# A change to a kernel

A Trainium2 kernel in raw Bass. Each change is traced through the code before it is run; then its result is given, and at the end why.

## The inputs

From the reference program:

~~~python
kernel_name = 'mk_decoder_preln_d2_seqx_r4_d52c7d'
~~~

The reference program's inputs, by name, type and shape:

~~~text
x: float32 [2, 1024, 256]
ctx_1024: float32 [2, 64, 256]
L0_attn_Wq: float32 [256, 1024]
L0_attn_Wkv: float32 [256, 2048]
L0_attn_Wo: float32 [1024, 256]
L0_attn_bo: float32 [256]
L0_attn_rel_emb: float32 [32, 16]
L0_xattn_Wq: float32 [256, 512]
L0_xattn_Wk: float32 [256, 512]
L0_xattn_Wv: float32 [256, 512]
L0_xattn_Wo: float32 [512, 256]
L0_xattn_bo: float32 [256]
L0_ffn_norm_weight: float32 [256]
L0_ffn_gate_weight: bfloat16 [8, 256]
L0_ffn_gate_bias: bfloat16 [8]
L0_ffn_mlp1_weight: bfloat16 [8, 512, 256]
L0_ffn_mlp1_bias: bfloat16 [8, 512]
L0_ffn_mlp2_weight: bfloat16 [8, 256, 256]
L0_ffn_mlp2_bias: bfloat16 [8, 256]
L1_attn_la_wqs: float32 [16, 256, 64]
L1_attn_la_wks: float32 [16, 256, 64]
L1_attn_la_wvs: float32 [16, 256, 64]
L1_attn_la_pw: float32 [1024, 256]
L1_attn_la_pb: float32 [256]
L1_attn_la_g: float32 [256]
L1_attn_la_b: float32 [256]
L1_attn_lf_w1: float32 [256, 1024]
L1_attn_lf_b1: float32 [1024]
L1_attn_lf_w2: float32 [1024, 256]
L1_attn_lf_b2: float32 [256]
L1_attn_lf_g: float32 [256]
L1_attn_lf_b: float32 [256]
L1_attn_sa_wqs: float32 [16, 256, 64]
L1_attn_sa_wks: float32 [16, 256, 64]
L1_attn_sa_wvs: float32 [16, 256, 64]
L1_attn_sa_pw: float32 [1024, 256]
L1_attn_sa_pb: float32 [256]
L1_attn_sa_g: float32 [256]
L1_attn_sa_b: float32 [256]
L1_attn_pf_w1: float32 [256, 1024]
L1_attn_pf_b1: float32 [1024]
L1_attn_pf_w2: float32 [1024, 256]
L1_attn_pf_b2: float32 [256]
L1_attn_pf_g: float32 [256]
L1_attn_pf_b: float32 [256]
L1_xattn_W_qa: float32 [8, 256, 256]
L1_xattn_b_qa: float32 [8, 256]
L1_xattn_W_ka: float32 [8, 256, 256]
L1_xattn_b_ka: float32 [8, 256]
L1_xattn_W_va: float32 [8, 256, 256]
L1_xattn_b_va: float32 [8, 256]
L1_xattn_W_qt: float32 [8, 256, 256]
L1_xattn_b_qt: float32 [8, 256]
L1_xattn_W_kt: float32 [8, 256, 256]
L1_xattn_b_kt: float32 [8, 256]
L1_xattn_W_vt: float32 [8, 256, 256]
L1_xattn_b_vt: float32 [8, 256]
L1_xattn_W_o: float32 [8, 256, 256]
L1_xattn_b_o: float32 [8, 256]
L1_xattn_W_ffn: float32 [8, 256, 256]
L1_xattn_b_ffn: float32 [8, 256]
L1_xattn_gamma: float32 [8, 256]
L1_xattn_beta: float32 [8, 256]
L1_xattn_gating_factor: float32 [8]
L1_ffn_Wg: float32 [256, 8]
L1_ffn_A: float32 [8, 256, 16]
L1_ffn_B: float32 [8, 16, 256]
~~~

## The kernel

This version passes the check below. Parts that the changes do not touch are left out, as marked.

~~~python
import math
from contextlib import ExitStack, contextmanager
import numpy as np
import concourse.bass as bass
from concourse import mybir
F32 = mybir.dt.float32
F32R = mybir.dt.float32r
BF16 = mybir.dt.bfloat16
ALU = mybir.AluOpType
ACT = mybir.ActivationFunctionType
AX = mybir.AxisListType
P = 128
D = 256
KC = D // P
B, T = 2, 1024
# ... lines 16 to 20 left out
CP = PT * P
# ... lines 22 to 24 left out
H0, DH = 16, 64
# ... lines 26 to 31 left out
SEG = 32
FF = 1024
EH, EHD = 8, 32
# ... lines 35 to 49 left out
class Banks:
    def __init__(self, sig, banks, units):
        self.sig, self.banks, self.units = sig, banks, units
        self.at = {u: i for i, u in enumerate(units)}
    def __call__(self, stage, n):
        return self.banks[self.at[stage, n] % len(self.banks)]
    def take(self, pe, stage, n):
        i = self.at[stage, n]
# ... lines 58 to 69 left out
def turn(nc, sig):
    with nc.Block() as block:
        yield block
    sig.clear()
def spread(ap, n):
    return ap.unsqueeze(2).broadcast_to([ap.shape[0], ap.shape[1], n])
def over_tiles(ap, n):
    return ap.unsqueeze(1).broadcast_to([ap.shape[0], n, ap.shape[1]])
def norm_buffers(sb, name, tiles=PT):
    return sb(f"{name}_st", [P, tiles, 6]), sb(f"{name}_mv", [P, tiles, 2]), sb(f"{name}_rs", [P, tiles])
def norm_stats(v, sig, ln, s, x, buffers):
    st, mv, _ = buffers
# ... lines 82 to 91 left out
    _, mv, rs = buffers
# ... lines 93 to 99 left out
def norm_apply(v, sig, ln, s, x, out, buffers):
    _, mv, rs = buffers
    v.wait_ge(sig(f"{ln}_rstd"), s + 1)
    for t in range(rs.shape[1]):
        v.tensor_scalar(out[:, t, :], x[:, t, :], mv[:, t, 0:1], rs[:, t:t + 1],
                        ALU.subtract, ALU.mult).then_inc(sig(f"{ln}_h"), 1)
# ... lines 106 to 109 left out
def part_columns(pe, sig, banks, stage, n, rows, ident, dt=F32):
    bank = banks.take(pe, stage, n)
    if dt != F32:
        bank = bank.bitcast(dt)
    for k in range(KC):
        for t in range(PT):
            last = pe.transpose(bank[:, (k * PT + t) * P:(k * PT + t + 1) * P], rows[:, t, k * P:(k + 1) * P], ident[:, :])
# ... lines 117 to 119 left out
        bank = banks.take(pe, stage, s * (count // 2) + u)
# ... lines 121 to 126 left out
def part_rows(pe, sig, banks, stage, n, cols, weight, pieces, width=D):
    bank = banks.take(pe, stage, n)
# ... lines 129 to 138 left out
        bank = banks.take(pe, stage, s * (count // 2) + u)
# ... lines 140 to 147 left out
    bank = banks.take(pe, stage, n)
# ... lines 149 to 153 left out
def top_two(v, sig, name, chain, logits, rev, w):
# ... lines 155 to 158 left out
    chain(v.tensor_tensor(eq[:, :, :], eq[:, :, :], revb, ALU.mult))
    chain(v.tensor_reduce(mark[:, :], eq[:, :, :], AX.X, ALU.max))
    chain(v.tensor_tensor(one[:, :, :], revb, spread(mark[:, :], E0), ALU.is_equal))
    chain(v.scalar_tensor_tensor(rest[:, :, :], one[:, :, :], -HUGE, logits[:, :, :], ALU.mult, ALU.add))
# ... lines 163 to 165 left out
def top_two_weights(v, sig, name, chain, rev, w, combine, s, made=False):
# ... lines 167 to 169 left out
    chain(v.tensor_tensor(eq[:, :, :], eq[:, :, :], revb, ALU.mult))
# ... lines 171 to 174 left out
    if not made:
        chain(v.tensor_scalar(first, w["e"][:, :], 1.0, None, ALU.add))
        chain(v.reciprocal(first, first))
        chain(v.tensor_tensor(second, first, w["e"][:, :], ALU.mult))
    chain(v.tensor_tensor(one[:, :, :], one[:, :, :], spread(first, E0), ALU.mult))
    chain(v.tensor_tensor(two[:, :, :], two[:, :, :], spread(second, E0), ALU.mult))
# ... lines 181 to 194 left out
def prepare(nc, A, S, K, psum, hT, raw, W):
    ident, identb, mhalf = K["ident"], K["identb"], K["mhalf"]
    with ExitStack() as ctx:
        sig = Signals(nc, ctx, "s")
        def sb(name, shape, dt=F32):
            return ctx.enter_context(nc.sbuf_tensor(f"s_{name}", shape, dt))
# ... lines 201 to 217 left out
        with nc.Block() as block:
            @block.sync
            def _(sp):
                for c in range(NCH):
                    sp.dma_start(x[:, c, :, :], A["x_rev"][c * CH:(c + 1) * CH, :].rearrange("(t p) d -> p t d", p=P)).then_inc(sig(f"ld_x{c}"), 16)
                sp.wait_ge(sig("table_out"), 4)
                sp.dma_start(S["table"][:, :], table[:, :]).then_inc(sig("st"), 16)
                sp.wait_ge(sig("zeroed"), 3)
                for wn in range(B * WIN):
                    sp.dma_start(S["vb"][wn, :, :], zero[:, :]).then_inc(sig("st_zero"), 16)
                sp.wait_ge(sig("st_zero"), 16 * B * WIN)
                sp.wait_ge(sig("bv_out"), 1)
                for hd in range(XH):
                    dst = S["vb"].rearrange("w (h k) n -> h w k n", h=XH)[hd, :, :, hd * DH:(hd + 1) * DH]
                    sp.dma_start(dst, vrow[:, hd * DH:(hd + 1) * DH]).then_inc(sig("st"), 16)
                sp.wait_ge(sig("kb_out"), 2)
                sp.dma_start(S["kb"].rearrange("w p n -> p w n"),
                             kb[:, :, :, :].rearrange("p w h k -> p w (h k)")).then_inc(sig("st"), 16)
                sp.wait_ge(sig("ek_out"), 2 * 4)
                sp.dma_start(S["ek"].rearrange("b p n -> p b n"),
                             ek[:, :, :, :, :].rearrange("p b s m k -> p b (s m k)")).then_inc(sig("st"), 16)
                sp.wait_ge(sig("ev_out"), 1)
                sp.dma_start(S["ev"].rearrange("b p n -> p b n"), ev[:, :, :]).then_inc(sig("st"), 16)
                sp.wait_ge(sig("st"), 16 * (1 + XH + 3))
            @block.gpsimd
            def _(g):
                def rstd(c):
                    norm_rstd(g, sig, f"n{c}", 0, norms[c], mhalf)
                g.memset(mhalf[:, :], -0.5).then_inc(sig("half"), 1)
                g.wait_ge(sig("half"), 1)
                rstd(0)
                g.memset(kb[:, :, :, :], 0.0).then_inc(sig("zeroed"), 1)
                rstd(1)
                g.wait_ge(sig("ld_b"), 16 * 4)
                for b in range(B):
                    g.tensor_tensor(hc[:, :, b * NKEY:(b + 1) * NKEY], ctxT[:, :, b * NKEY:(b + 1) * NKEY],
                                    pe_[:, :, :], ALU.add).then_inc(sig("hc"), 1)
                rstd(2)
                g.memset(ek[:, :, :, :, :], 0.0).then_inc(sig("zeroed"), 1)
                rstd(3)
                g.memset(zero[:, :], 0.0).then_inc(sig("zeroed"), 1)
            @block.scalar
            def _(a):
                for dst, src in ((emb[:, :], A["rel_emb"]), (hot[:, :], A["hot"])):
                    a.dma_start(dst, src).then_inc(sig("ld_table"), 16)
                for name in ("ident", "eye", "rev"):
                    a.dma_start(K[name][:, :], A[name]).then_inc(sig("ld_k"), 16)
                for dst, src in ((ctxT[:, :, :], A["ctxT"]), (pe_[:, :, :], A["posT"]),
                                 (wk[:, :, :], A["b_wk"]), (wv[:, :, :], A["b_wv"])):
                    a.dma_start(dst, src).then_inc(sig("ld_b"), 16)
                for dst, src in ((we[:, :, :, :], A["e_wk"]), (be[:, :, :], A["e_bk"]), (wev[:, :, :, :], A["e_wv"]),
                                 (bev[:, :], A["e_bv"]), (cs[:, :, :], A["e_kcs"]), (gate[:, :], A["e_gate"])):
                    a.dma_start(dst, src).then_inc(sig("ld_e"), 16)
                a.dma_start(raw[:, :, :].rearrange("p k n -> p (k n)"), A["a_wqkv"][0, :, :]).then_inc(sig("ld_raw"), 16)
                for c in range(4):
                    a.wait_ge(sig("table_ps"), c + 1)
                    a.activation(table[:, c * 512:(c + 1) * 512], psum[0:H0, c, :], ACT.Copy).then_inc(sig("table_out"), 1)
                a.wait_ge(sig("ld_e"), 16 * 6)
                a.activation(gate[:, :], gate[:, :], ACT.Sigmoid).then_inc(sig("gate"), 1)
                a.wait_ge(sig("zeroed"), 3)
                a.wait_ge(sig("bk_ps"), 1)
                for hd in range(2):
                    for hp in range(4):
                        keys = psum[hd * DH:(hd + 1) * DH, 4, hp * P:(hp + 1) * P].rearrange("p (w k) -> p w k", k=WK)
                        last = a.activation(kb[hd * DH:(hd + 1) * DH, :, hp, hd * WK:(hd + 1) * WK], keys, ACT.Copy)
                    last.then_inc(sig("kb_out"), 1)
                a.wait_ge(sig("ld_raw"), 16)
                a.activation(W[:, 0, :, :], raw[:, :, :], ACT.Copy).then_inc(sig("w_hi"), 1)
                for u, (c, k) in enumerate(units):
                    a.wait_ge(sig("hT_ps"), u + 1)
                    a.activation(hT[0][:, k, c * CH:(c + 1) * CH], psum[:, empty[u][0], :], ACT.Copy).then_inc(sig("hT_hi"), 1)
            @block.tensor
            def _(pe):
# ... lines 291 to 321 left out
                for u, (c, k) in enumerate(units):
# ... lines 323 to 325 left out
                    for t in range(NT):
                        last = pe.transpose(psum[:, bank, t * P:(t + 1) * P], h[:, c, t, k * P:(k + 1) * P], ident[:, :])
                    last.then_inc(sig("hT_ps"), 1)
            @block.vector
            def _(v):
# ... lines 331 to 338 left out
                v.tensor_copy(identb[:, :], ident[:, :])
# ... lines 340 to 343 left out
                chain(v.tensor_scalar(gate[:, :], gate[:, :], EHD ** -0.5, None, ALU.mult))
                for s in range(2):
                    v.wait_ge(sig("ek_ps"), s + 1)
                    for m in range(KC):
                        i = 2 * s + m
                        for sw, dst in ((0, t1), (1, t2)):
                            chain(v.scalar_tensor_tensor(dst[:, i, :], psum[:, 6 + s, (sw * KC + m) * P:(sw * KC + m + 1) * P],
                                                         be[:, 2 * s + sw, m:m + 1], cs[:, sw, :], ALU.add, ALU.mult))
                        chain(v.tensor_tensor(t1[:, i, :], t1[:, i, :], t2[:, i, :], ALU.add))
                        chain(v.tensor_scalar(t1[:, i, :], t1[:, i, :], gate[:, 0:1] if s else EHD ** -0.5, None, ALU.mult))
                    for hd in range(4):
                        rows = slice(hd * EHD, (hd + 1) * EHD)
                        for b in range(B):
                            last = v.tensor_copy(ek[rows, b, s, :, hd * NKEY:(hd + 1) * NKEY],
                                                 t1[rows, 2 * s:2 * s + 2, b * NKEY:(b + 1) * NKEY])
# ... lines 359 to 369 left out
def self_attention(nc, A, S, K, psum):
    ident = K["ident"]
    with ExitStack() as ctx:
        def sb(name, shape, dt=F32):
            return ctx.enter_context(nc.sbuf_tensor(f"a_{name}", shape, dt))
        hT = [sb("hT_hi", [P, KC, N], F32R), sb("hT_lo", [P, KC, N], F32R)]
        raws = [sb(f"raw{r}", [P, KC, 3 * P]) for r in range(2)]
        Ws = [sb(f"W{r}", [P, 2, KC, 3 * P], F32R) for r in range(2)]
        prepare(nc, A, S, K, psum, hT, raws[0], Ws[0])
        KT = T // P
        GQ = 2 * P
        QH, QL, KH, KL = (sb(n, [P, B, T], F32R) for n in ("QH", "QL", "KH", "KL"))
        V = sb("V", [P, B, KT, P])
        strip = sb("strip", [P, 2, 2, STRIP])
        RING, SUMS = 4, 12
# ... lines 385 to 391 stand in the diff
        NI, NG = len(tiles), len(tiles) // 2
        parts = [("k", 0), ("k", 1), ("q", 0), ("q", 1)] + [("v", c) for c in range(KT // 2)]
        NU = len(parts)
        ACT_V = NU - 4
        units = [(pair, b, what, c) for pair, b in blocks for what, c in parts]
        bank_p, bank_o = psum[:, 7, :], psum[:, 6, :]
        def unit_bank(u):
# ... lines 399 to 404 stand in the diff
            return pT[:, n // 2 % 2, hl, 4 * j:4 * j + 4, (qt % 2) * P:(qt % 2 + 1) * P]
        sig = Signals(nc, ctx, "a")
        with turn(nc, sig) as block:
            @block.sync
            def _(sp):
                def load_strips(pair):
                    for hl in range(2):
                        row = S["table"][pair * 2 + hl:pair * 2 + hl + 1, :]
                        sp.dma_start(strip[:, pair % 2, hl, :],
                                     bass.AP(row.tensor, row.offset, [[1, P], [1, STRIP]])).then_inc(sig(f"ld_strip{pair % 2}"), 16)
                def load_raw(pair):
                    sp.dma_start(raws[pair % 2][:, :, :].rearrange("p k n -> p (k n)"),
                                 A["a_wqkv"][pair, :, :]).then_inc(sig(f"ld_raw{pair % 2}"), 16)
                load_strips(0)
                load_raw(1)
                load_strips(1)
                for g in range(NG):
                    pair, b, qt = tiles[2 * g]
                    sp.wait_ge(sig("o_out"), g + 1)
                    sp.dma_start(S["oT"][pair, :, b * T + qt * P:b * T + qt * P + GQ], o[:, g % 2, :]).then_inc(sig(f"st{g % 2}"), 16)
                    if g % 8 == 2 and pair + 2 < HP:
                        sp.wait_ge(sig("w_lo"), pair + 1)
                        load_raw(pair + 2)
                    if g % 8 == 7 and pair + 2 < HP:
                        sp.wait_ge(sig("biased"), 4 * (g + 1))
                        load_strips(pair + 2)
                for r in range(2):
                    sp.wait_ge(sig(f"st{r}"), 16 * NG // 2)
            @block.tensor
            def _(pe):
                def scores(n):
                    _, b, qt = tiles[n]
                    if n % KT == 0:
                        pe.wait_ge(sig("proj_out"), NU * (n // KT) + 4)
                    if n:
                        pe.wait_ge(sig("biased"), 2 * n)
                    q = slice(qt * P, (qt + 1) * P)
                    for c in range(2):
                        k = slice(c * CH, (c + 1) * CH)
                        for i, (qq, kk) in enumerate(((QH, KH), (QL, KH), (QH, KL))):
                            for hl in range(2):
                                rows = slice(hl * DH, (hl + 1) * DH)
                                last = pe.matmul(scores_banks(hl)[:, c, :], qq[rows, b, q], kk[rows, b, k],
                                                 start=i == 0, stop=i == 2)
                                if c == 1 and i == 2:
# ... lines 450 to 456 stand in the diff
                        for k in range(4):
                            kt = 4 * j + k
                            last = pe.transpose(psum[:, 4 + j, k * P:(k + 1) * P], sm[:, st % RING, kt * P:(kt + 1) * P], ident[:, :])
                        last.then_inc(sig("p_ps"), 1)
                def values(g, half):
                    _, b, _ = tiles[2 * g]
                    if half == 0:
# ... lines 464 to 483 stand in the diff
                    bank, W = unit_bank(u), Ws[pair % 2]
                    if u >= NU:
                        pe.wait_ge(sig("proj_out"), u)
                    if u % (2 * NU) == 0 and pair:
                        pe.wait_ge(sig("w_lo"), pair)
                    terms = passes(KC)
                    tok = slice(b * T + c * CH, b * T + (c + 1) * CH)
                    if what in "qk":
# ... lines 492 to 507 left out
                for n in range(NI):
                    if n + 1 < NI:
# ... lines 510 to 512 left out
                        values(n // 2 - 1, n % 2)
                    transposed(n, 1)
                    if NU + n < len(units):
                        project(NU + n)
                values(NG - 1, 0)
                values(NG - 1, 1)
            @block.scalar
            def _(a):
                def exps(st):
# ... lines 522 to 538 stand in the diff
                    a.wait_ge(sig("proj_ps"), u + 1)
                    if what == "k":
                        if u % NU == 0 and u >= 2 * NU:
                            a.wait_ge(sig("scores"), 2 * KT * (u // NU - 1))
                        last = a.activation(KH[:, b, c * CH:(c + 1) * CH], bank, ACT.Copy)
                    elif what == "q":
                        last = a.activation(QH[:, b, (1 - c) * CH:(2 - c) * CH], bank[:, ::-1], ACT.Copy, scale=-DH ** -0.5)
                    else:
                        if u % NU == ACT_V and u >= 2 * NU:
                            a.wait_ge(sig("o_ps"), KT // 2 * (u // NU - 1))
                        last = a.activation(V[:, b, 2 * c:2 * c + 2, :], bank.rearrange("p (t s n) -> p t s n", t=2, s=2)[:, :, 0, :], ACT.Copy)
                    last.then_inc(sig("proj_hi"), 1)
                def split(pair):
                    a.wait_ge(sig(f"ld_raw{pair % 2}"), 16 * ((pair + 1) // 2))
                    if pair > 1:
                        a.wait_ge(sig("proj_ps"), 2 * NU * (pair - 1))
                    a.activation(Ws[pair % 2][:, 0, :, :], raws[pair % 2][:, :, :], ACT.Copy).then_inc(sig("w_hi"), 1)
                for u in range(NU):
                    project(u)
                exps(0)
# ... lines 559 to 565 stand in the diff
                    emptied(2 * n + 1)
                    if n + 1 < NI:
                        exps(2 * n + 3)
                    if NU + n < len(units):
# ... lines 570 to 577 stand in the diff
                    n, hl = st // 2, st % 2
                    pair, b, qt = tiles[n]
                    if st >= RING:
                        v.wait_ge(sig("p_ps"), 2 * (st - RING + 1))
                    v.wait_ge(sig("scores"), st + 1)
                    if n % (2 * KT) == 0:
                        v.wait_ge(sig(f"ld_strip{pair % 2}"), 32 * (pair // 2 + 1))
                    at = st % SUMS
                    v.tensor_tensor_reduce(out=sm[:, st % RING, :], in0=scores_banks(hl).rearrange("p c n -> p (c n)"),
                                           in1=strip[:, pair % 2, hl, qt * P:qt * P + T],
                                           scale=1.0, scalar=HUGE, op0=ALU.add, op1=ALU.min,
                                           accum_out=mn[:, at:at + 1]).then_inc(sig("biased"), 1)
# ... lines 590 to 604 stand in the diff
                    v.wait_ge(sig("proj_hi"), u + 1)
                    if what == "k":
                        tok = slice(c * CH, (c + 1) * CH)
                        last = v.tensor_tensor(KL[:, b, tok], bank, KH[:, b, tok].bitcast(F32), ALU.subtract)
                    elif what == "q":
                        tok = slice((1 - c) * CH, (2 - c) * CH)
                        last = v.scalar_tensor_tensor(QL[:, b, tok], bank[:, ::-1], -DH ** -0.5, QH[:, b, tok].bitcast(F32),
                                                      ALU.mult, ALU.subtract)
                    else:
                        rows = V[:, b, 2 * c:2 * c + 2, :]
                        last = v.tensor_tensor(rows, rows, bank.rearrange("p (t s n) -> p t s n", t=2, s=2)[:, :, 1, :], ALU.add)
                    last.then_inc(sig("proj_out"), 1)
                def split(pair):
                    v.wait_ge(sig("w_hi"), pair)
                    v.tensor_tensor(Ws[pair % 2][:, 1, :, :], raws[pair % 2][:, :, :], Ws[pair % 2][:, 0, :, :].bitcast(F32),
                                    ALU.subtract).then_inc(sig("w_lo"), 1)
                for u in range(NU):
# ... lines 622 to 630 stand in the diff
                        biased(2 * n + 2)
                    emptied(2 * n)
# ... lines 633 to 644 stand in the diff
        def _(sp):
            for s, part in enumerate(rows):
                for dst, src in part:
                    sp.dma_start(dst, src).then_inc(have(f"rows{s}"), 16)
        @block.scalar
        def _(a):
            for name, dst, src in weights:
                a.dma_start(dst, src).then_inc(have(name), 16)
        @block.gpsimd
        def _(g):
            if zeros is not None:
                g.memset(zeros, 0.0)
def cross_and_mixture(nc, A, S, K, psum):
    ident, identb, mhalf, rev = K["ident"], K["identb"], K["mhalf"], K["rev"]
    with ExitStack() as ctx:
        sig, have = Signals(nc, ctx, "b"), Signals(nc, ctx, "bw")
        def sb(name, shape, dt=F32):
            return ctx.enter_context(nc.sbuf_tensor(f"b_{name}", shape, dt))
# ... lines 663 to 671 left out
        XR = 3
# ... lines 673 to 679 left out
        pT = sb("pT", [P, CP])
# ... lines 681 to 719 left out
        def loaded(eng, s):
            if s < 2:
                eng.wait_ge(have(f"rows{s}"), 16 * 4)
# ... lines 723 to 729 left out
        with turn(nc, sig) as block:
            @block.sync
            def _(sp):
                def fetch(s):
                    sp.wait_ge(sig("ay_out"), s - 1)
                    sp.wait_ge(sig("bv_ps"), 2 * (s - 1))
                    for dst, src in inputs(s):
                        sp.dma_start(dst, src).then_inc(sig(f"ld{s % 2}"), 16)
                def store(s):
                    r = s % 2
                    sp.wait_ge(sig("x3"), s + 1)
                    sp.dma_start(S["x3"][s * CP:(s + 1) * CP, :].rearrange("(t p) d -> p t d", p=P),
                                 x3[:, r, :, :]).then_inc(sig(f"st{r}"), 16)
                    grid = S["x3p"].rearrange("(b i s t l) d -> b s l i t d", b=B, i=SEG, s=BP, t=PT)
                    for l in range(P // SEG):
                        sp.dma_start(grid[s // BP, s % BP, l, :, :, :],
                                     x3[l * SEG:(l + 1) * SEG, r, :, :]).then_inc(sig(f"st{r}"), 16)
                for s in every_step:
                    if s + 2 < NP:
                        fetch(s + 2)
                    if s > 1:
                        store(s - 2)
                for r in range(2):
                    sp.wait_ge(sig(f"st{r}"), 16 * (1 + P // SEG) * NP // 2)
            @block.tensor
            def _(pe):
                def attention(stage, s):
# ... lines 757 to 761 left out
                    elif stage == "bT":
                        pe.wait_ge(sig("bn_h"), PT * (s + 1))
                        part_columns(pe, sig, banks, "bT", s, h, ident)
# ... lines 765 to 777 left out
                    elif stage == "bp":
                        pe.wait_ge(sig("b_probs"), s + 1)
                        bank = banks.take(pe, "bp", s)
                        for t in range(PT):
                            last = pe.transpose(bank[:, t * P:(t + 1) * P],
                                                pr[:, t * XH:(t + 1) * XH, :].rearrange("p g k -> p (g k)"), ident[:, :])
                        last.then_inc(sig("bp_ps"), 1)
                    elif stage == "bv":
                        pe.wait_ge(sig("bp_out"), s + 1)
                        for u in range(2):
                            bank = banks.take(pe, "bv", 2 * s + u)
                            for i in range(2):
                                m = 2 * u + i
                                last = pe.matmul(bank[:, i * CP:(i + 1) * CP], vb[:, r, m * P:(m + 1) * P], pT[:, :], start=True, stop=True)
# ... lines 792 to 796 left out
                def gating(stage, s):
# ... lines 798 to 809 left out
                    elif stage == "mc":
                        pe.wait_ge(sig("m_combine"), s + 1)
                        bank = banks.take(pe, "mc", s)
                        for t in range(PT):
                            last = pe.transpose(bank[0:E0, t * P:(t + 1) * P], comb[:, s % 2, t, :], ident[:, :])
# ... lines 815 to 822 left out
                def up(s, e):
                    pe.wait_ge(have("w1"), 16)
                    for part in range(2):
                        bank = banks.take(pe, "m1", 2 * (s * E0 + e) + part)
                        for m in range(KC):
                            at = e * 2 * I0 + part * I0 + m * P
                            for k in range(KC):
                                last = pe.matmul(bank[:, m * CP:(m + 1) * CP], w1[:, k, at:at + P], nT[:, s % 2, k, :],
# ... lines 831 to 852 left out
            @block.scalar
            def _(a):
# ... lines 855 to 860 left out
                def high(s, e):
# ... lines 862 to 865 left out
                    a.activation(act_hi[:, e % 2, :, :], act[:, e % 2, :, :], ACT.Copy).then_inc(sig("m_hi"), 1)
                for s in every_step:
                    front, middle, back = s < NP, 0 < s <= NP, s > 1
                    p, q = s - 1, s - 2
                    if back:
# ... lines 871 to 878 left out
                        a.activation(acc[:, :, :], tiles_of(banks("mb", q)), ACT.Copy).then_inc(sig("mb_out"), 1)
                    if middle:
# ... lines 881 to 883 left out
                        a.activation(nT[:, p % 2, :, :], halves(banks("mT", p).bitcast(BF16)[:, 0:2 * CP]), ACT.Copy).then_inc(sig("mT_out"), 1)
                    if back:
                        sigmoid(q, 3)
                    if front:
                        a.wait_ge(sig("bT_ps"), s + 1)
                        a.activation(hT[:, :, :], halves(banks("bT", s)), ACT.Copy).then_inc(sig("bT_out"), 1)
# ... lines 890 to 892 left out
                    if front:
                        for u in range(2):
                            a.wait_ge(sig("bq_ps"), 2 * s + u + 1)
                            a.activation(qT[:, 2 * u:2 * u + 2, :], halves(banks("bq", 2 * s + u)), ACT.Copy,
                                         scale=DH ** -0.5).then_inc(sig("bq_out"), 1)
# ... lines 898 to 907 left out
                    if front:
                        a.wait_ge(sig("bp_ps"), s + 1)
                        a.activation(pT[:, :], banks("bp", s)[:, 0:CP], ACT.Copy).then_inc(sig("bp_out"), 1)
# ... lines 911 to 913 left out
                    if middle:
# ... lines 915 to 917 left out
                        a.activation(cT[:, p % 2, :], banks("mc", p)[0:E0, 0:CP], ACT.Copy).then_inc(sig("mc_out"), 1)
                    if back:
                        sigmoid(q, 7)
                    if front:
                        for u in range(2):
                            a.wait_ge(sig("bv_ps"), 2 * s + u + 1)
                            a.activation(bo[:, 2 * u:2 * u + 2, :], halves(banks("bv", 2 * s + u)), ACT.Copy).then_inc(sig("bv_out"), 1)
# ... lines 925 to 927 left out
            @block.gpsimd
            def _(g):
# ... lines 930 to 934 left out
                def gated(s, e):
# ... lines 936 to 939 left out
                    g.tensor_tensor(gs[:, n % ER, :, :], gate[:, n % ER, :, :], sg[:, n % ER, :, :], ALU.mult).then_inc(sig("m_gs"), 1)
# ... lines 941 to 945 left out
                for s in every_step:
# ... lines 947 to 952 left out
                    if middle:
                        g.wait_ge(sig("m_ss"), PT * s)
                        g.tensor_scalar(ss[:, :], ss[:, :], 1.0 / D, EPS, ALU.mult, ALU.add).then_inc(sig("m_ms"), 1)
# ... lines 956 to 974 left out
                    if front:
                        g.wait_ge(sig("b_inv"), s + 1)
                        g.tensor_tensor(pr[:, :, :], pr[:, :, :], spread(mx[:, :], WK), ALU.mult).then_inc(sig("b_probs"), 1)
# ... lines 978 to 991 left out
            @block.vector
            def _(v):
# ... lines 994 to 1009 left out
                def activated(s, e):
# ... lines 1011 to 1015 left out
                    v.scalar_tensor_tensor(act[:, e % 2, :, :], lin[:, n % ER, :, :], 1.0 - LIMIT, gs[:, n % ER, :, :],
                                           ALU.max, ALU.mult).then_inc(sig("m_act"), 1)
                def weighted(s, e):
# ... lines 1019 to 1021 left out
                    for t in range(PT):
                        last = v.scalar_tensor_tensor(acc[:, t, :], banks("m2", n)[:, t * D:(t + 1) * D],
                                                      comb[:, s % 2, t, e:e + 1], acc[:, t, :], ALU.mult, ALU.add)
                    last.then_inc(sig("m2_out"), 1)
                for s in every_step:
# ... lines 1027 to 1030 left out
                    if middle:
                        rows, normed = x2[:, p % XR, :, :], xc[:, p % 2, :, :]
                        norm_stats(v, sig, "mn", p, rows, mn)
                    if back:
                        clipped(q, 1)
                    if middle:
                        norm_apply(v, sig, "mn", p, rows, normed, mn)
                        for t in range(PT):
# ... lines 1039 to 1041 left out
                            v.scalar_tensor_tensor(junk[:, t, :], normed[:, t, :], 1.0, normed[:, t, :], ALU.mult, ALU.mult,
# ... lines 1043 to 1055 left out
                    if middle:
# ... lines 1057 to 1059 left out
                        for t in range(PT):
                            v.scalar_tensor_tensor(nr[:, t, :], normed[:, t, :], ss[:, t:t + 1], nw[:, :],
                                                   ALU.mult, ALU.mult).then_inc(sig("m_normed"), 1)
# ... lines 1063 to 1093 left out
                    if front:
                        v.wait_ge(sig("b_exp"), s + 1)
                        chain(v.tensor_reduce(mx[:, :], pr[:, :, :], AX.X, ALU.add))
                        v.reciprocal(mx[:, :], mx[:, :]).then_inc(sig("b_inv"), 1)
# ... lines 1098 to 1136 left out
def group_attention(nc, A, S, K, psum, ph, normed_first):
    ident, mhalf, eye = K["ident"], K["mhalf"], K["eye"]
    src = S["x3"] if normed_first else S["a2p"]
    with ExitStack() as ctx:
        sig, have = Signals(nc, ctx, ph), Signals(nc, ctx, f"{ph}w")
        def sb(name, shape, dt=F32):
            return ctx.enter_context(nc.sbuf_tensor(f"{ph}_{name}", shape, dt))
        wqkv = sb("wqkv", [P, 3, 2, KC, H0 * DH], F32R)
# ... lines 1145 to 1154 left out
        val = sb("val", [P, PT, H0 * DH])
# ... lines 1156 to 1189 left out
        def loaded(eng, s):
            if s < 2:
                eng.wait_ge(have(f"rows{s}"), 16)
# ... lines 1193 to 1198 left out
        with turn(nc, sig) as block:
            @block.sync
            def _(sp):
                def fetch(s):
                    if normed_first:
                        sp.wait_ge(sig("dl_h"), PT * (s - 1))
                    else:
                        sp.wait_ge(sig("e_pb"), s - 1)
                        sp.wait_ge(sig("dT_ps"), s - 1)
                    dst, rows = rows_in(s)
                    sp.dma_start(dst, rows).then_inc(sig(f"ld_x{s % 2}"), 16)
                def fetch_residual(s):
                    r = s % 2
                    if s >= 2:
                        sp.wait_ge(sig("result"), s - 1)
                    sp.dma_start(x[:, r, :, :], S["x3p"][s * CP:(s + 1) * CP, :].rearrange("(t p) d -> p t d", p=P)
                                 ).then_inc(sig(f"ld_res{r}"), 16)
                def store(s):
                    sp.wait_ge(sig("result"), s + 1)
                    if normed_first:
                        grid = S["a2p"].rearrange("(b i s t l) d -> b s l i t d", b=B, i=SEG, s=BP, t=PT)
                        for l in range(P // SEG):
                            sp.dma_start(grid[s // BP, s % BP, l, :, :, :],
                                         w[l * SEG:(l + 1) * SEG, :, :]).then_inc(sig("st"), 16)
                    else:
                        sp.dma_start(S["x4p"][s * CP:(s + 1) * CP, :].rearrange("(t p) d -> p t d", p=P),
                                     w[:, :, :]).then_inc(sig("st"), 16)
                for i, (name, both, buffer) in enumerate(split[4:]):
                    sp.wait_ge(sig("w_lo"), 4 + i)
                    sp.dma_start(whole(both, buffer), A[f"{ph}_{name}"]).then_inc(have(name), 16)
                if not normed_first:
                    fetch_residual(0)
                    fetch_residual(1)
                for s in range(NP):
                    if s + 2 < NP:
                        fetch(s + 2)
                    store(s)
                    if not normed_first and s + 2 < NP:
                        fetch_residual(s + 2)
                sp.wait_ge(sig("st"), STORES * NP)
            @block.tensor
            def _(pe):
                def scores(s, t):
                    for par in range(2):
                        bank = banks.take(pe, "ds", 4 * s + 2 * t + par)
                        half_rows = slice(par * DH, (par + 1) * DH)
# ... lines 1245 to 1250 left out
                def values(s, t):
                    pe.wait_ge(sig("d_blocks"), PT * s + t + 1)
                    pe.wait_ge(sig("dv_out"), 4 * s + 2 * (t + 1))
                    for n in range(2):
                        bank = banks.take(pe, "do", 4 * s + 2 * t + n)
                        for i in range(4):
                            m = 4 * n + i
                            for par in range(2):
                                last = pe.matmul(bank[par * DH:(par + 1) * DH, i * P:(i + 1) * P],
                                                 val[:, t, (2 * m + par) * DH:(2 * m + par + 1) * DH],
                                                 blocks[:, t, par * HP + m, :], start=True, stop=True)
                        last.then_inc(sig("do_ps"), 1)
                def columns(s):
# ... lines 1264 to 1267 left out
                    part_columns(pe, sig, banks, "dT", s, e[:, s % 2, :, :], ident)
                for s in range(NP + 1):
# ... lines 1270 to 1292 left out
                    if back:
                        pe.wait_ge(sig("a1"), s)
                        part_columns(pe, sig, banks, "fT", s - 1, z, ident)
# ... lines 1296 to 1313 left out
            @block.scalar
            def _(a):
                def high_part(which):
                    for name, both, buffer in which:
                        a.wait_ge(have(name), 16)
                        a.activation(both[:, 0, :, :], whole(both, buffer), ACT.Copy).then_inc(sig("w_hi"), 1)
                def columns(s):
# ... lines 1321 to 1323 left out
                    a.activation(eT[:, 0, :, :], halves(banks("dT", s)), ACT.Copy).then_inc(sig("dT_hi"), 1)
                high_part(split[:1])
                for s in range(NP + 1):
                    front, back = s < NP, s > 0
                    if front:
# ... lines 1329 to 1331 left out
                        for u in range(4):
# ... lines 1333 to 1335 left out
                            a.activation(qT[:, 2 * u:2 * u + 2, :], halves(banks("dq", 4 * s + u)), ACT.Copy,
                                         scale=DH ** -0.5).then_inc(sig("dq_out"), 1)
                        for u in range(4):
# ... lines 1339 to 1341 left out
                            a.activation(val[:, u // 2, (u % 2) * 512:(u % 2 + 1) * 512], banks("dv", 4 * s + u), ACT.Copy).then_inc(sig("dv_out"), 1)
                    if back:
# ... lines 1344 to 1346 left out
                        a.activation(zT[:, 0, :, :], halves(banks("fT", s - 1)), ACT.Copy).then_inc(sig("fT_hi"), 1)
# ... lines 1348 to 1353 left out
                    if back:
# ... lines 1355 to 1358 left out
                        for u in range(4):
# ... lines 1360 to 1368 left out
                            a.activation(h1[:, 0, 2 * u:2 * u + 2, :], whole_h1[u % 2][:, :, :], ACT.Copy).then_inc(sig("h1_hi"), 1)
                    if front:
# ... lines 1371 to 1374 left out
                        for i in range(4):
                            a.wait_ge(sig("do_ps"), 4 * s + i + 1)
                            t, n = i // 2, i % 2
                            a.activation(oT[:, 0, 4 * n:4 * n + 4, t * P:(t + 1) * P],
                                         banks("do", 4 * s + i).rearrange("p (m q) -> p m q", m=4), ACT.Copy).then_inc(sig("do_hi"), 1)
                        if not back:
                            high_part(split[4:])
            @block.gpsimd
            def _(g):
# ... lines 1384 to 1397 left out
                for s in range(NP + 1):
                    front, back = s < NP, s > 0
                    if back:
                        norm_rstd(g, sig, "dn", s - 1, dn, mhalf)
                        g.wait_ge(sig("dn_h"), PT * s)
                        chain(g.tensor_tensor(z[:, :, :], z[:, :, :], over_tiles(vec[:, 1, :], PT), ALU.mult))
# ... lines 1404 to 1410 left out
                    if front:
                        for t in range(PT):
                            n = PT * s + t
                            g.wait_ge(sig("d_inv"), n + 1)
                            g.tensor_tensor(pr[:, t, :, :], pr[:, t, :, :], spread(mx[:, t, :], SEG),
                                            ALU.mult).then_inc(sig("d_scaled"), 1)
# ... lines 1417 to 1421 left out
                    if back:
# ... lines 1423 to 1425 left out
                        chain(g.tensor_tensor(w[:, :, :], w[:, :, :], over_tiles(vec[:, 4, :], PT), ALU.mult))
# ... lines 1427 to 1432 left out
            @block.vector
            def _(v):
# ... lines 1435 to 1460 left out
                def inverse(s, t):
                    v.wait_ge(sig("d_exp"), PT * s + t + 1)
                    chain(v.tensor_reduce(mx[:, t, :], pr[:, t, :, :], AX.X, ALU.add))
                    v.reciprocal(mx[:, t, :], mx[:, t, :]).then_inc(sig("d_inv"), 1)
                def transposed(s, t):
# ... lines 1466 to 1468 left out
                    for q in range(P // SEG):
                        part = slice(q * SEG, (q + 1) * SEG)
                        last = v.transpose(blocks[part, t, :, part], pr[part, t, :, :])
# ... lines 1472 to 1481 left out
                def outputs(s, which):
                    for i in which:
                        v.wait_ge(sig("do_hi"), 4 * s + i + 1)
                        at = (slice(4 * (i % 2), 4 * (i % 2) + 4), slice(i // 2 * P, (i // 2 + 1) * P))
                        v.tensor_tensor(oT[:, 1, at[0], at[1]], banks("do", 4 * s + i).rearrange("p (m q) -> p m q", m=4),
                                        oT[:, 0, at[0], at[1]].bitcast(F32), ALU.subtract).then_inc(sig("do_out"), 1)
# ... lines 1488 to 1496 left out
                for s in range(NP + 1):
# ... lines 1498 to 1523 left out
                    if front:
                        shifted(s, 0)
                        shifted(s, 1)
                        inverse(s, 0)
                        inverse(s, 1)
# ... lines 1529 to 1539 left out
                    if front:
                        if s + 1 < NP:
                            low_columns("dT", s + 1, eT)
                        outputs(s, range(4))
# ... lines 1544 to 1556 left out
def context_and_low_rank(nc, A, S, K, psum, out):
    ident, mhalf, rev = K["ident"], K["mhalf"], K["rev"]
    with ExitStack() as ctx:
        sig, have = Signals(nc, ctx, "e"), Signals(nc, ctx, "ew")
        def sb(name, shape, dt=F32):
            return ctx.enter_context(nc.sbuf_tensor(f"e_{name}", shape, dt))
# ... lines 1563 to 1579 left out
        pT = sb("pT", [P, EH, CP])
# ... lines 1581 to 1600 left out
        with turn(nc, sig) as block:
            @block.sync
            def _(sp):
                grid = out.rearrange("b (j s t l) d -> b s l j t d", j=SEG, s=BP, t=PT)
                for s in range(NP):
                    sp.wait_ge(sig("fo_out"), s + 1)
                    for l in range(P // SEG):
                        sp.dma_start(grid[s // BP, s % BP, l, :, :, :],
                                     o[l * SEG:(l + 1) * SEG, s % 2, :, :]).then_inc(sig(f"st{s % 2}"), 16)
                for r in range(2):
                    sp.wait_ge(sig(f"st{r}"), 16 * (P // SEG) * NP // 2)
            @block.tensor
            def _(pe):
                def attention(stage, s, i):
                    n = s * per.get(stage, 1) + i
                    if stage == "eT":
                        pe.wait_ge(sig("en_h"), PT * (s + 1))
                        part_columns(pe, sig, banks, "eT", s, h, ident)
# ... lines 1619 to 1636 left out
                    elif stage == "ep":
# ... lines 1638 to 1640 left out
                        for j in range(4):
                            last = pe.transpose(bank[:, j * P:(j + 1) * P], pr[:, t, 4 * m + j, :], ident[:, :])
                        last.then_inc(sig("ep_ps"), 1)
                    elif stage == "eo":
                        pe.wait_ge(sig("ep_out"), NU * (s + 1))
                        bank = banks.take(pe, "eo", n)
                        for j in range(4):
                            hd = 4 * i + j
                            last = pe.matmul(bank[j * EHD:(j + 1) * EHD, 0:CP], ev[:, s // BP, hd * EHD:(hd + 1) * EHD], pT[:, hd, :],
                                             start=True, stop=True)
                        last.then_inc(sig("eo_ps"), 1)
                def behind(stage, s):
# ... lines 1653 to 1656 left out
                    elif stage == "gT":
                        pe.wait_ge(sig("e_xn"), s + 1)
                        part_columns(pe, sig, banks, "gT", s, y, ident)
# ... lines 1660 to 1663 left out
                    elif stage == "fT":
                        pe.wait_ge(sig("fn_h"), PT * (s + 1))
                        part_columns(pe, sig, banks, "fT", s, f, ident)
# ... lines 1667 to 1686 left out
            def _(a):
                def columns(stage, s, cols, reader, count):
# ... lines 1689 to 1691 left out
                    a.activation(cols[:, :, :], halves(banks(stage, s)), ACT.Copy).then_inc(sig(f"{stage}_out"), 1)
                def ranks(s):
# ... lines 1694 to 1696 left out
                    a.activation(hwT[:, 0, :], banks("fh", s)[:, 0:CP], ACT.Copy).then_inc(sig("fh_out"), 1)
                def exps(s, i):
# ... lines 1699 to 1707 left out
                def probs(s, i):
# ... lines 1709 to 1712 left out
                    a.activation(pT[:, 4 * m:4 * m + 4, t * P:(t + 1) * P],
                                 banks("ep", NU * s + i).rearrange("p (h q) -> p h q", h=4), ACT.Copy).then_inc(sig("ep_out"), 1)
                for s in every_step:
# ... lines 1716 to 1730 left out
                    if front:
# ... lines 1732 to 1735 left out
                        for m in range(KC):
# ... lines 1737 to 1739 left out
                            a.activation(oT[:, m, :], banks("eo", KC * s + m)[:, 0:CP], ACT.Copy).then_inc(sig("eo_out"), 1)
# ... lines 1741 to 1743 left out
            def _(g):
# ... lines 1745 to 1754 left out
                def probs(s, i):
                    g.wait_ge(sig("e_inv"), NU * s + i + 1)
                    part = pr[:, i // KC, 4 * (i % KC):4 * (i % KC) + 4, :]
                    g.tensor_tensor(part, part, spread(total[:, i, :], P), ALU.mult).then_inc(sig("e_probs"), 1)
# ... lines 1759 to 1785 left out
            def _(v):
                chain = Chain(v, sig("v_chain"))
                def first_stats(s):
                    v.wait_ge(have(f"rows{s}"), 16)
# ... lines 1790 to 1813 left out
                def inverse(s, i):
                    v.wait_ge(sig("es_out"), NU * s + i + 1)
                    v.reciprocal(total[:, i, :], total[:, i, :]).then_inc(sig("e_inv"), 1)
# ... lines 1817 to 1887 left out
def program(nc, A, out):
    def scratch(name, shape, dt=F32):
        return nc.dram_tensor(name, shape, dt, kind="Internal").ap()
    S = {"table": scratch("table", [H0, 2 * T]),
         "kb": scratch("kb", [B * WIN, P, 4 * 2 * WK]), "vb": scratch("vb", [B * WIN, P, 512]),
         "ek": scratch("ek", [B, P, 2 * KC * 4 * NKEY]), "ev": scratch("ev", [B, P, D]),
         "oT": scratch("oT", [HP, P, N]), "x3": scratch("x3", [N, D]), "x3p": scratch("x3p", [N, D]),
         "a2p": scratch("a2p", [N, D]), "x4p": scratch("x4p", [N, D])}
    with ExitStack() as ctx:
        K = {name: ctx.enter_context(nc.sbuf_tensor(name, shape, dt))
             for name, shape, dt in (("ident", [P, P], F32), ("identb", [P, P], BF16), ("eye", [P, SEG], F32),
                                     ("rev", [P, E0], F32), ("mhalf", [P, N // P], F32))}
        psum = ctx.enter_context(nc.psum_tensor("psum", [P, 8, 512], F32))
# ... lines 1901 to 1913 left out
def _tables():
# ... lines 1915 to 1926 left out
        both = np.stack([np.cos(ang), np.sin(ang) * sign])
# ... lines 1928 to 1930 left out
    return {"hot": hot, "posT": _pieces(sinus.T), "e_kcs": rotary(np.tile(np.arange(NKEY), B)), "e_cs": rotary(strided),
            "ident": np.eye(P, dtype=f32), "eye": np.tile(np.eye(SEG, dtype=f32), (P // SEG, 1)),
# ... lines 1933 to 1995 left out
~~~

## The check

Each version is built for the chip and then run in the instruction-level simulator with its race detector on. The run must end, and the outputs must be finite and agree with the reference within bounds. A version can fail by a data race, a semaphore race, a deadlock, NaN or inf, wrong values, a read of memory that it has not written, or a refusal by the build. The simulator fills memory that was never written with NaN and refuses most reads of bytes that still belong to an earlier tile. The race detector takes semaphore waits and drains, with what follows from them, as order. Queue order serves between TensorE's matmuls and transposes, except in the row-tile case below; on another engine it does not order a compute instruction's write after an earlier compute instruction's read, whatever the distance. It also counts as data races, when nothing orders them, two engines on one PSUM bank and 32-partition quadrant, reads included; two matmuls from different row tiles of one tiling mode into one bank and quadrant; and two Pool instructions in which different Q7 cores both read or both write the same 16 partitions, the cores being counted from each operand's start partition. A wait on an engine's compute instruction covers its earlier compute instructions. Most reads of SBUF or PSUM bytes last written under another tensor's name are refused, padding included.

## Change 1, to the kernel above

~~~diff
--- before.py
+++ after.py
@@ -385,7 +385,6 @@
         sm = sb("sm", [P, RING, T])
         mn, rsum = sb("mn", [P, SUMS]), sb("rsum", [P, SUMS])
         pT = sb("pT", [P, 2, 2, KT, GQ])
-        inv = sb("inv", [P, GQ])
         o = sb("o", [P, 2, GQ])
         blocks = [(pair, b) for pair in range(HP) for b in range(B)]
         tiles = [(pair, b, qt) for pair, b in blocks for qt in range(KT)]
@@ -399,6 +398,8 @@
             return psum[:, u, :] if u < NU else bank_p
         def scores_banks(hl):
             return psum[:, 2 * hl:2 * hl + 2, :]
+        def outputs(g):
+            return bank_o[:, g % 2 * GQ:(g % 2 + 1) * GQ]
         def probs(st, j):
             n, hl = st // 2, st % 2
             qt = tiles[n][2]
@@ -450,7 +451,7 @@
                                     last.then_inc(sig("scores"), 1)
                 def transposed(n, hl):
                     st = 2 * n + hl
-                    pe.wait_ge(sig("exps"), st + 1)
+                    pe.wait_ge(sig("scaled"), st + 1)
                     for j, emptied in enumerate(("pT_act", "pT_dve")):
                         if st:
                             pe.wait_ge(sig(emptied), st)
@@ -464,20 +465,14 @@
                         pe.wait_ge(sig("pT_act"), 4 * (g + 1))
                         pe.wait_ge(sig("pT_dve"), 4 * (g + 1))
                         pe.wait_ge(sig("proj_out"), NU * (2 * g // KT + 1))
-                        if g:
-                            pe.wait_ge(sig("o_out"), g)
+                        if g > 1:
+                            pe.wait_ge(sig("o_out"), g - 1)
                     for kt in range(half * KT // 2, (half + 1) * KT // 2):
                         for hl in range(2):
                             rows = slice(hl * DH, (hl + 1) * DH)
-                            pe.matmul(bank_o[rows, 0:GQ], V[:, b, kt, rows], pT[:, g % 2, hl, kt, :],
-                                      start=kt == 0, stop=kt == KT - 1)
+                            last = pe.matmul(outputs(g)[rows, :], V[:, b, kt, rows], pT[:, g % 2, hl, kt, :],
+                                             start=kt == 0, stop=kt == KT - 1)
                     if half:
-                        pe.wait_ge(sig("inverse"), g + 1)
-                        for t in range(2):
-                            for hl in range(2):
-                                at = (4 * g + 2 * t + hl) % SUMS
-                                last = pe.matmul(bank_o[hl * DH:(hl + 1) * DH, GQ + t * P:GQ + (t + 1) * P],
-                                                 rsum[:, at:at + 1].broadcast_to([P, DH]), ident[:, :], start=True, stop=True)
                         last.then_inc(sig("o_ps"), 1)
                 def project(u):
                     pair, b, what, c = units[u]
@@ -522,17 +517,17 @@
                     a.wait_ge(sig("biased"), st + 1)
                     at = st % SUMS
                     if st >= SUMS:
-                        a.wait_ge(sig("o_ps"), st // 4 - 2)
+                        a.wait_ge(sig("scaled"), st - SUMS + 1)
                     a.activation(sm[:, st % RING, :], sm[:, st % RING, :], ACT.Exp, scale=-1.0,
                                  bias=mn[:, at:at + 1], accum_out=rsum[:, at:at + 1]).then_inc(sig("exps"), 1)
                 def emptied(st):
                     a.wait_ge(sig("p_ps"), 2 * st + 1)
                     a.activation(probs(st, 0), psum[:, 4, :].rearrange("p (k q) -> p k q", k=4), ACT.Copy).then_inc(sig("pT_act"), 1)
-                def spread_inverse(g):
+                def stored(g):
                     a.wait_ge(sig("o_ps"), g + 1)
-                    if g:
-                        a.wait_ge(sig("o_out"), g)
-                    a.activation(inv[:, :], bank_o[:, GQ:2 * GQ], ACT.Copy).then_inc(sig("inv_out"), 1)
+                    if g >= 2:
+                        a.wait_ge(sig(f"st{g % 2}"), 16 * (g // 2))
+                    a.activation(o[:, g % 2, :], outputs(g), ACT.Copy).then_inc(sig("o_out"), 1)
                 def project(u):
                     _, b, what, c = units[u]
                     bank = unit_bank(u)
@@ -559,7 +554,7 @@
                 exps(1)
                 for n in range(NI):
                     if n % 2 == 0 and n > 2:
-                        spread_inverse(n // 2 - 2)
+                        stored(n // 2 - 2)
                     emptied(2 * n)
                     if n + 1 < NI:
                         exps(2 * n + 2)
@@ -570,8 +565,14 @@
                         project(NU + n)
                     if n % (2 * KT) == 2 and n // (2 * KT) + 1 < HP:
                         split(n // (2 * KT) + 1)
-                spread_inverse(NG - 2)
-                spread_inverse(NG - 1)
+                stored(NG - 2)
+                stored(NG - 1)
+            @block.gpsimd
+            def _(g):
+                for st in range(2 * NI):
+                    at = st % SUMS
+                    g.wait_ge(sig("inverse"), st + 1)
+                    g.tensor_scalar(sm[:, st % RING, :], sm[:, st % RING, :], rsum[:, at:at + 1], None, ALU.mult).then_inc(sig("scaled"), 1)
             @block.vector
             def _(v):
                 def biased(st):
@@ -590,15 +591,10 @@
                 def emptied(st):
                     v.wait_ge(sig("p_ps"), 2 * st + 2)
                     v.tensor_copy(probs(st, 1), psum[:, 5, :].rearrange("p (k q) -> p k q", k=4)).then_inc(sig("pT_dve"), 1)
-                def inverted(g):
-                    v.wait_ge(sig("exps"), 4 * (g + 1))
-                    part = rsum[:, 4 * g % SUMS:4 * g % SUMS + 4]
-                    v.reciprocal(part, part).then_inc(sig("inverse"), 1)
-                def normed(g):
-                    v.wait_ge(sig("inv_out"), g + 1)
-                    if g >= 2:
-                        v.wait_ge(sig(f"st{g % 2}"), 16 * (g // 2))
-                    v.tensor_tensor(o[:, g % 2, :], bank_o[:, 0:GQ], inv[:, :], ALU.mult).then_inc(sig("o_out"), 1)
+                def inverted(st):
+                    v.wait_ge(sig("exps"), st + 1)
+                    at = st % SUMS
+                    v.reciprocal(rsum[:, at:at + 1], rsum[:, at:at + 1]).then_inc(sig("inverse"), 1)
                 def project(u):
                     _, b, what, c = units[u]
                     bank = unit_bank(u)
@@ -622,9 +618,9 @@
                     project(u)
                 biased(0)
                 biased(1)
+                inverted(0)
                 for n in range(NI):
-                    if n % 2 == 0 and n > 2:
-                        normed(n // 2 - 2)
+                    inverted(2 * n + 1)
                     if n and NU + n - 1 < len(units):
                         project(NU + n - 1)
                     if n + 1 < NI:
@@ -633,12 +629,10 @@
                     if n + 1 < NI:
                         biased(2 * n + 3)
                     emptied(2 * n + 1)
-                    if n % 2:
-                        inverted(n // 2)
+                    if n + 1 < NI:
+                        inverted(2 * n + 2)
                     if n % (2 * KT) == 3 and n // (2 * KT) + 1 < HP:
                         split(n // (2 * KT) + 1)
-                normed(NG - 2)
-                normed(NG - 1)
 def start(nc, have, rows, weights, zeros=None):
     with nc.Block() as block:
         @block.sync
~~~

### Trace

1. The hunks, in order.
- `inv` is removed from SBUF.
- New `outputs(g)`: columns `g % 2 * 256` to `+256` of `bank_o = psum[:, 6, :]`.
- PE `transposed` waits on `scaled` in place of `exps`.
- PE `values`: the wait becomes `o_out >= g - 1` for `g > 1`; matmuls write `outputs(g)[rows, :]`; the `inverse` wait and the four broadcast matmuls go; `o_ps` hangs on the last value matmul.
- ACT `exps` waits `scaled >= st - 11` in place of `o_ps`. `spread_inverse` becomes `stored`: copies `outputs(g)` to `o[:, g % 2, :]`, waits `o_ps` and `st{g % 2}`, increments `o_out`.
- ACT loop and tail call `stored`.
- New GpSimd block: `sm[:, st % 4, :] *= rsum[:, at]`, waits `inverse`, increments `scaled`.
- DVE `inverted` works per step `st` on one `rsum` column; `normed` is removed.
- DVE loop: `inverted(0)`, then `inverted(2n+1)` at the top and `inverted(2n+2)` at the bottom of trip n.

2. Sizes. `GQ = 256`, `KT = 8`, `NU = 8`. The definition of `HP` is left out; with `H0 = 16` taken in pairs it is 8, so `NI = 128`, `NG = 64` and there are 256 steps. Bank 6 holds 512 fp32 columns, so `outputs(0)` is columns 0 to 255 and `outputs(1)` is columns 256 to 511 of one and the same 2 KiB bank. Rows `hl * 64` to `+64` for `hl` 0 and 1 cover all four quadrants.

3. Operand legality. The GpSimd instruction touches `sm` and `rsum`, both SBUF fp32 from partition 0, with no PSUM operand. `stored` is an ACT read of PSUM, shape [128, 256], into `o[:, g % 2, :]`, also [128, 256]. Each core keeps its own 16 partitions in consecutive Pool instructions, since every operand starts at partition 0. All of these are legal.

4. The `sm` and `rsum` chain for step st. `biased(st)` writes slot `st % 4`; `exps(st)` waits `biased >= st+1`; `inverted(st)` waits `exps >= st+1`; Pool waits `inverse >= st+1`; PE waits `scaled >= st+1`. DVE issues inversions in the order 0, 1 (n=0 top), 2 (n=0 bottom), 3 (n=1 top), and so on to 255 (n=127 top), so the count `st+1` names inversion st. The slot's reuse by `biased(st+4)` waits `p_ps >= 2*(st+1)`, which follows the transposes of st and so the Pool write. `exps(12)` rewrites `rsum[:, 0]` after `scaled >= 1`, which covers both the reciprocal and the Pool read. `mn[:, at]` is rewritten by `biased(st+12)`, behind transposes of step st+8 and therefore behind `exps(st)`.

5. Can the new chain deadlock? DVE trip n top, `inverted(2n+1)`, needs `exps(2n+1)`. ACT issues it in trip n-1 after `emptied(2n-1)`, which needs `transposed(n-1, 1)`, which needs `scaled >= 2n` and so `inverted(2n-1)` from DVE trip n-1 top, and `pT_dve >= 2n-1` from DVE `emptied(2n-2)` in trip n-1. At the bottom, `inverted(2n+2)` needs `exps(2n+2)`, issued after ACT `emptied(2n)` and needing `biased(2n+2)`, both earlier. ACT `stored(n//2 - 2)` at n=4 needs `o_ps >= 1`, from `values(0, 1)` in PE trip 3, ahead of the transposes ACT next waits for. Every wait points backward in these trips. PE loop lines 510 to 512 are left out; the printed `values(n // 2 - 1, n % 2)` fixes the trip of each call.

6. Accumulation bits. The Trainium skill, "PSUM — Partial Sum Buffer", states that a first matmul clears the written-bits of the whole bank on its quadrants, but not the data, and that matmuls complete in program order. `values(g, 1)` ends group g before `values(g+1, 0)` issues `start=True`, so no open group loses its bits, and the finished sums in the other half stay readable. The two `hl` groups sit in different quadrants.

7. `o` reuse. `stored(2)` waits `st0 >= 16`, the store of group 0; `stored(63)` waits `st1 >= 496`, 31 stores for groups 1 to 61. The SP store waits `o_out >= g+1`, now counted by ACT, once per group. The wait that left with `normed` is carried over intact.

8. Bank 6: is the ACT read in `stored(g)` ordered against the PE writes of group g+1? In the old code `values(g+1, 0)` waited `o_out >= g+1`, so both readers of group g had finished before PE touched the bank again. The new line is `if g > 1: pe.wait_ge(sig("o_out"), g - 1)`.
- PE trips 2 and 3 run `values(0, 0)` and `values(0, 1)`; `o_ps` becomes 1.
- ACT trip 4 opens with `stored(0)`: wait `o_ps >= 1`, read bank 6 columns 0 to 255, all partitions.
- PE trip 4 runs `values(1, 0)`: it writes bank 6 columns 256 to 511, with no `o_out` wait because `g = 1`.

9. Does another wait of `values(1, 0)` cover `stored(0)`? `pT_act >= 8` is met by ACT `emptied(7)`, in trip 3, before `stored(0)`. `pT_dve >= 8` is DVE `emptied(7)` in trip 3; the latest ACT work behind it is `exps(7)` and `project(10)`, both from ACT trip 2. `proj_out >= 8` is older still. `scores(5)` waits `biased >= 10`, DVE trip 3. If `transposed(4, 0)` stands before `values` in the left-out lines, it waits `pT_act >= 8` and `scaled >= 9`, which leads to `exps(8)` in ACT trip 3. None reaches ACT trip 4. In the other direction `stored(0)` waits only on `o_ps >= 1`, which precedes group 1. The ACT read and the PE write are unordered.

10. Do disjoint columns help? The same skill page says that a different address in the same bank and quadrant still collides, and that the guard has to be by bank and quadrant. The check also counts two engines on one bank and quadrant as a race. Both accesses span all 128 partitions of bank 6.

11. Middle and end. For g=31, PE trip 64 runs `values(31, 0)` with `o_out >= 30`, covering `stored(29)` only, while ACT trip 64 opens with `stored(30)`. At the tail `values(63, 0)` waits `o_out >= 62`, that is `stored(61)`, and `pT_act >= 256`; `stored(62)` follows `emptied(255)` on ACT and is again uncovered. The same pattern recurs for every group.

12. Weighing. The normalisation chain, the `o` ring, operand legality and the written-bits all close, and no wait cycle appears. The one fault is the unordered pair on PSUM bank 6, first met at `stored(0)` against `values(1, 0)` in trip 4. It holds on every schedule because no semaphore path joins the two. The forecast is a data race in the form of a PSUM bank conflict.

Verdict before the run: it fails with a data race (chance of passing: 4 in 100).

### Result

The version failed with a data race.

~~~text
PsumBankConflict: PSUM bank conflict (core 0): PE WRITE(psum) and the earlier Activation READ(psum) both use PSUM bank 6, partitions 0-31, and nothing orders them: the earlier instruction is Activation instruction #70 and engine PE is only synchronized with Activation instructions through #67.
Prior Instruction I-7516 : ACT Activation wait:S[a_o_ps]>=1 out=[dt.float32@a_o_set:[[512, 128], [1, 256]]] in=[dt.float32@psum_set+3072:[[4096, 128], [1, 256]], 0, 1, 0] func=ActivationFunctionType.Copy  update:S[a_o_out]++1
Current Instruction I-938 :  PE Matmult wait:S[a_proj_out]>=8 out=[dt.float32@psum_set+3328:[[4096, 64], [1, 256]]] in=[dt.float32@a_pT_set+4096:[[8192, 128], [1, 256]], dt.float32@a_V_set:[[2048, 128], [1, 64]]] start_tensor_calc=True stop_tensor_calc=False tile_size=(128, 64) tile_position=(0, 0) 
~~~

## Trying a fix

Step 8 found this fault. I-7516, waiting `a_o_ps` >= 1, is `stored(0)`; I-938, writing 256 columns past it in bank 6, starts `values(1, 0)`. The repair must wait for group g-1's copy; disjoint columns cannot serve, so the old threshold returns.

~~~diff
--- before.py
+++ after.py
@@ -466,6 +466,6 @@
                         pe.wait_ge(sig("pT_dve"), 4 * (g + 1))
                         pe.wait_ge(sig("proj_out"), NU * (2 * g // KT + 1))
-                        if g > 1:
-                            pe.wait_ge(sig("o_out"), g - 1)
+                        if g:
+                            pe.wait_ge(sig("o_out"), g)
                     for kt in range(half * KT // 2, (half + 1) * KT // 2):
                         for hl in range(2):
~~~

With `o_out >= g`, `stored(g - 1)` has finished before group g writes bank 6, in the tail too. The new risk is a wait cycle: PE trip 2g+2 now waits for the copy that opens ACT trip 2g+2, but that copy needs only `o_ps >= g` from PE trip 2g+1 and earlier ACT work. The Pool chain appears ordered; a fault hidden in left-out lines remains a small risk. Chance of passing: 91 in 100.

The patched version passed the check.

The pass confirms that `pe.wait_ge(sig("o_out"), g)` cures the fault, with no wait cycle in the simulator; the patched version was not run on a chip. It gives up the overlap of `stored(g - 1)` with `values(g, 0)`. In the forecast, "needs only `o_ps >= g`" is false: `stored` also waits for `st{g % 2}` from its third group on. The trips rest partly on left-out loop lines.

## Why change 1 failed

The rule comes from the Trainium skill, "PSUM — Partial Sum Buffer": two engines must not access one bank and quadrant at once, even at different addresses. In the original kernel `pe.wait_ge(sig("o_out"), g)` kept group g out of the bank until both readers of group g-1 were done. A chip would be harmed where the two overlap: that page reports a collision error and wrong data for colliding readers.

The trace in hindsight. Steps 8 to 10 decided it. One statement in step 9 is false: the latest Activation work behind DVE `emptied(7)` is not from trip 2. It waits `p_ps >= 16`, which follows `transposed(3, 1)` and its wait `pT_act >= 7`, met by Activation `emptied(6)` in trip 3. That still precedes `stored(0)`, so the step's conclusion stands. Step 2 inferred `HP` as 8 from `H0 = 16`, and steps 5, 8, 9 and 11 placed the `values` calls in trips with part of the PE loop left out. The patched version keeps the GpSimd block, `inverted`, both halves of `outputs(g)` and the `o` ring waits, so the closures of steps 3 to 7 hold in the simulator. The later pairs of step 11 were not shown failing one by one; the restored wait covers each of them.

To carry over. When a change double-buffers a matmul output inside one PSUM bank and relaxes the TensorE wait by one group, check that every write to that bank and quadrant is still ordered against the other engine's read of the other half. Within one quadrant of a bank, separate columns do not let two engines work at the same time, whether they read or write.
